# Feed-forward output path: moving PSUM evacuation of the F tiles to the Scalar engine and the gate multiply to GpSimd for all but the last batch

A Trainium2 kernel in raw Bass, reviewed for correctness before it was run.

## The reference

~~~python
import numpy as np
import jax
import jax.numpy as jnp
def _softmax(x, axis=-1):
    return jax.nn.softmax(x, axis=axis)
def _gelu(x):
    return jax.nn.gelu(x, approximate=True)
def _silu(x):
    return jax.nn.silu(x)
def _sigmoid(x):
    return jax.nn.sigmoid(x)
def _layernorm(x, axis=-1, eps=1e-05):
    m = jnp.mean(x, axis=axis, keepdims=True)
    v = jnp.var(x, axis=axis, keepdims=True)
    return (x - m) / jnp.sqrt(v + eps)
def _scatter_add(tgt, idx, src, axis=0):
    return tgt.at[idx].add(src)
def _segment_sum(src, seg, n):
    return jax.ops.segment_sum(src, seg, n)
kernel_name = 'mk_adaln_d1_jaxref_r8_ed65a6'
def setup_inputs(seed: int=0):
    np.random.seed(seed)
    _w = jnp.asarray
    def _L0_attn_setup():
        import jax, jax.numpy as jnp
        import numpy as np
        H = 512
        D = H // 4
        key = jax.random.key(seed)
        k1, k2, k3, k4, k5 = jax.random.split(key, 5)
        x = jax.random.normal(k1, (4, 512, H), dtype=jnp.float32)
        s_in = 1.0 / np.sqrt(H)
        Wqkv = jax.random.normal(k2, (H, 3 * D), dtype=jnp.float32) * s_in
        bqkv = jax.random.normal(k3, (3 * D,), dtype=jnp.float32) * 0.01
        Wo = jax.random.normal(k4, (D, H), dtype=jnp.float32) * (1.0 / np.sqrt(D))
        bo = jax.random.normal(k5, (H,), dtype=jnp.float32) * 0.01
        return {'x': x, 'Wqkv': Wqkv, 'bqkv': bqkv, 'Wo': Wo, 'bo': bo}
    _L0_attn_in = _L0_attn_setup()
    def _L0_ffn_setup():
        import jax, jax.numpy as jnp
        import numpy as np
        NUM_EXPERTS = 4
        HIDDEN = 512
        RANK = 8
        ALPHA = 8.0
        SCALE = ALPHA / RANK
        key = jax.random.key(seed)
        ks = jax.random.split(key, 6)
        B, T, H, E, R = (4, 512, HIDDEN, NUM_EXPERTS, RANK)
        x = jax.random.normal(ks[0], (B, T, H), dtype=jnp.float32)
        W_up = jax.random.normal(ks[1], (H, H), dtype=jnp.float32) / np.sqrt(H)
        gate_w = jax.random.normal(ks[2], (E, H), dtype=jnp.float32) / np.sqrt(H)
        expert_bias = jnp.zeros((E,), dtype=jnp.float32)
        lora_A = jax.random.normal(ks[3], (E, R, H), dtype=jnp.float32) / np.sqrt(H)
        lora_B = jax.random.normal(ks[4], (E, H, R), dtype=jnp.float32) * 0.01
        return {'x': x, 'W_up': W_up, 'gate_w': gate_w, 'expert_bias': expert_bias, 'lora_A': lora_A, 'lora_B': lora_B}
    _L0_ffn_in = _L0_ffn_setup()
    _L0_c = _w((lambda *s: np.random.randn(*s).astype(np.float32) * 0.05)(4, 512))
    _L0_wmod = _w((lambda *s: np.random.randn(*s).astype(np.float32) * 0.05)(512, 6 * 512) * 512 ** (-0.5))
    _d = {'L0_attn_x': _L0_attn_in['x'], 'L0_attn_Wqkv': _L0_attn_in['Wqkv'], 'L0_attn_bqkv': _L0_attn_in['bqkv'], 'L0_attn_Wo': _L0_attn_in['Wo'], 'L0_attn_bo': _L0_attn_in['bo'], 'L0_ffn_W_up': _L0_ffn_in['W_up'], 'L0_ffn_gate_w': _L0_ffn_in['gate_w'], 'L0_ffn_expert_bias': _L0_ffn_in['expert_bias'], 'L0_ffn_lora_A': _L0_ffn_in['lora_A'], 'L0_ffn_lora_B': _L0_ffn_in['lora_B'], 'L0_c': _L0_c, 'L0_wmod': _L0_wmod}
    _x0 = _d['L0_attn_x']
    _d['L0_attn_x'] = jax.random.normal(jax.random.fold_in(jax.random.key(seed), 1), (4, 512, 512), dtype=_x0.dtype)
    del _x0
    return _d
def reference(L0_attn_x, L0_attn_Wqkv, L0_attn_bqkv, L0_attn_Wo, L0_attn_bo, L0_ffn_W_up, L0_ffn_gate_w, L0_ffn_expert_bias, L0_ffn_lora_A, L0_ffn_lora_B, L0_c, L0_wmod):
    def _L0_attn_ref(x, Wqkv, bqkv, Wo, bo):
        import jax, jax.numpy as jnp
        import numpy as np
        H = 512
        D = H // 4
        B, S, C = x.shape
        d = C // 4
        qkv = jnp.einsum('bsc,cf->bsf', x, Wqkv) + bqkv
        qkv = qkv.reshape(B, S, 3, d)
        q, k, v = (qkv[:, :, 0], qkv[:, :, 1], qkv[:, :, 2])
        scale = 1.0 / jnp.sqrt(jnp.float32(d)).astype(x.dtype)
        attn = jnp.einsum('bqd,bkd->bqk', q, k) * scale
        attn = jax.nn.softmax(attn, axis=-1)
        out = jnp.einsum('bqk,bkd->bqd', attn, v)
        return jnp.einsum('bqd,dc->bqc', out, Wo) + bo
    def _L0_ffn_ref(x, W_up, gate_w, expert_bias, lora_A, lora_B):
        import jax, jax.numpy as jnp
        import numpy as np
        NUM_EXPERTS = 4
        HIDDEN = 512
        RANK = 8
        ALPHA = 8.0
        SCALE = ALPHA / RANK
        B, T, H = x.shape
        E = gate_w.shape[0]
        x_flat = x.reshape(-1, H)
        logits = x_flat @ gate_w.T + expert_bias
        top1 = jnp.argmax(logits, axis=-1)
        one_hot = jax.nn.one_hot(top1, E, dtype=x_flat.dtype)
        base_out = jnp.einsum('bth,oh->bto', x, W_up)
        z = jnp.einsum('nh,erh->ner', x_flat, lora_A)
        d = jnp.einsum('ner,ehr->neh', z, lora_B) * SCALE
        delta = jnp.einsum('neh,ne->nh', d, one_hot)
        return base_out + delta.reshape(B, T, H)
    x = L0_attn_x
    mod = (_silu(L0_c) @ L0_wmod).reshape(L0_c.shape[0], 6, 1, -1)
    sa, ca, ga, sb, cb, gb = (mod[:, 0], mod[:, 1], mod[:, 2], mod[:, 3], mod[:, 4], mod[:, 5])
    ga = (2 * (ga >= 0) - 1) * jnp.maximum(jnp.abs(ga), 0.25)
    gb = (2 * (gb >= 0) - 1) * jnp.maximum(jnp.abs(gb), 0.25)
    h = _layernorm(x, axis=-1) * (1 + ca) + sa
    x = x + ga * _L0_attn_ref(h, L0_attn_Wqkv, L0_attn_bqkv, L0_attn_Wo, L0_attn_bo)
    h = _layernorm(x, axis=-1) * (1 + cb) + sb
    x = x + gb * _L0_ffn_ref(h, L0_ffn_W_up, L0_ffn_gate_w, L0_ffn_expert_bias, L0_ffn_lora_A, L0_ffn_lora_B)
    return x
_drawn_inputs = setup_inputs
def setup_inputs(seed=0):
    import zlib
    import numpy as np
    out = dict(_drawn_inputs(seed))
    spreads = {'L0_ffn_expert_bias': (0.0, 0.8)}
    factors = {'L0_attn_Wqkv': 2.671,
     'L0_attn_bqkv': 8.0,
     'L0_attn_Wo': 2.689,
     'L0_attn_bo': 8.0,
     'L0_ffn_gate_w': 8.0,
     'L0_ffn_lora_A': 8.0,
     'L0_ffn_lora_B': 8.0}
    for name, (base, spread) in spreads.items():
        noise = np.random.default_rng([zlib.crc32(name.encode()), seed]).standard_normal(out[name].shape)
        drawn = base * np.exp(spread * noise) if base else spread * noise
        out[name] = jnp.asarray(drawn.astype(out[name].dtype))
    for name, factor in factors.items():
        out[name] = (out[name] * factor).astype(out[name].dtype)
    return out
~~~

## The kernel before

This version passed the check below.

Parts that the change does not touch are left out, as marked.

~~~python
from contextlib import ExitStack
import concourse.bass as bass
from concourse import mybir
ALU = mybir.AluOpType
ACT = mybir.ActivationFunctionType
AX_X = mybir.AxisListType.X
F32 = mybir.dt.float32
F32R = mybir.dt.float32r
P = 128
B = 4
T = 512
H = 512
D = 128
E = 4
R = 8
NT = T // P
NK = H // P
ER = E * R
GZ = E + ER
LAST = B - 1
LN_EPS = 1e-5
SCORE_SCALE = float(D) ** -0.5
GATE_FLOOR = 0.25
SEQ = ("ca", "sa", "ga", "sb", "cb", "gb")
SECTION = {"sa": 0, "ca": 1, "ga": 2, "sb": 3, "cb": 4, "gb": 5}
BY_POOL = {"ca": (0, 2), "sa": (0, 2), "ga": (0, 2), "sb": (0, 2), "cb": (0, 2), "gb": (0, 2)}
GATE_STEPS = 3
Z_STEPS = 6
ZROWS = 3 * ER
EQ_AT, FIRST_AT, ZM_AT = 160, 192, 256
def psum_plan():
# ... lines 32 to 50 left out
    for b in range(1, B):
        last = b == LAST
        steps = [("m", "S", b, t) for t in range(NT)] + [("m", "V", b), ("s", "F", b - 1, 0)]
        if not last:
# ... lines 55 to 77 left out
def adaln_block(nc: bass.Bass, x, wqkv, bqkv, wo, bo, wup, gate_w, expert_bias, lora_a, lora_b, c, wmod, out):
    place, earlier = psum_plan()
    with ExitStack() as ctx:
        def sb(name, shape, dt=F32):
            return ctx.enter_context(nc.sbuf_tensor(name, shape, dt))
        def sem(name):
            return ctx.enter_context(nc.semaphore(name))
        bank = [ctx.enter_context(nc.psum_tensor(f"bank{i}", [P, 512], F32)) for i in range(8)]
# ... lines 86 to 104 left out
        ga_bc = sb("ga_bc", [P, 2, H])
        gb_bc = sb("gb_bc", [P, 2, H])
        bo_bc = sb("bo_bc", [P, H])
        gabo = sb("gabo", [P, H])
# ... lines 109 to 145 left out
        zT = sb("zT", [P, T], F32R)
        f_gb = sb("f_gb", [P, 4, H])
        lora_b_rep = f_gb[:, 0, 0:NK * ZROWS].rearrange("p (k a z) -> p k a z", k=NK, a=3)
        fb_hi = f_gb[:, 1, :]
        stats = sb("stats", [P, 2, NT, 6])
        moments = sb("moments", [P, 2, NT, 2])
# ... lines 152 to 161 left out
        split_before = {"ga": "ca", "sb": "sa", "cb": "sb", "gb": "cb"}
        c_in, bqkv_in, wo_in, ga_rows_in, lora_b_in, bo_in, eb_in, wup_in = map(
            sem, ("c_in", "bqkv_in", "wo_in", "ga_rows_in", "lora_b_in", "bo_in", "eb_in", "wup_in"))
        mod_in = {s: sem(f"mod_in_{s}") for s in ("ga", "gb", "sb", "cb")}
        first_mod_in = {s: [sem(f"first_mod_in_{s}{kt}") for kt in range(NK)] for s in ("sa", "ca")}
        wqkv_in = [sem(f"wqkv_in{kt}") for kt in range(NK)]
        x0_in = [sem(f"x0_in{t}") for t in range(NT)]
        x_in = [sem(f"x_in{b}") for b in range(B)]
        ga_bc_in = [sem(f"ga_bc_in{i}") for i in range(2)]
        gb_bc_in = [sem(f"gb_bc_in{i}") for i in range(2)]
        gates_out = sem("gates_out")
        stored = sem("stored")
        last_out_ready = sem("last_out_ready")
        names = """
            const_ready pool_const eb_zero dve_const fold_ready silu_step cT_psum
            mod_hi mod_lo_dve mod_lo_pool mod_kt mod_row_ready modT_psum mod_sum_ready modT_ready
            sa_split_ready sb_split_ready gate_step gate_col_ready gate_row_psum gates_ready
            wqkv_hi_ready wqkv_lo_ready qb_row_psum qb_row_ready qb_col_psum qb_sum_ready qb_ready
            wup_hi_ready wup_lo_ready wo_ga_ready wo_hi_ready wo_lo_ready gabo_ready wupT_psum
            gateA_psum gzw_hi_ready gzw_lo_ready loraB_rep_ready loraB_psum lb_hi_ready lb_ready
            fb_psum fb_hi_ready fb_rows_ready gzb_psum gzb_sum_ready gz_bias_ready
            ln1_stats ln1_aggr ln1_var ln1_rstd xn1_ready x1T_psum h1_hi h1_lo
            qkv_psum qk_hi_ready qk_lo_ready vT_ready V_psum v_hi_ready v_lo_ready S_psum max_ready
            negmax_ready p_ready PT_psum pt_hi pt_lo O_psum o_hi_ready o_lo_ready inv_ready Y_psum
            xb_ready x2_ready ln2_stats ln2_aggr ln2_var ln2_rstd ln2_shift xn2_ready x2T_psum h2_hi
            h2_lo gz_psum gz_ready zl_psum z_step zsel_ready zst_ready zT_psum zT_ready F_psum
            f_gb_ready out_ready""".split()
        S = {n: sem(n) for n in names}
        def at(*name):
            return bank[place[name]]
        def emptied(kind, *of):
            b, i = (*of, 0, 0)[:2] if kind not in ("mod", "modT", "gate_row") else (0, 0)
            return {
                "cT": ("silu_step", 4), "gateA": ("gzw_lo_ready", 1), "loraB": ("lb_ready", 1),
                "wupT": ("wup_lo_ready", b + 1), "qb_row": ("qb_row_ready", 1), "qb_col": ("qb_sum_ready", 1),
                "fb": ("fb_rows_ready", 1), "gzb": ("gzb_sum_ready", 1),
                "x1T": ("h1_lo", NK * b + i + 1), "x2T": ("h2_lo", NK * b + i + 1),
                "qkv": ("vT_ready", b + 1) if i == 2 else ("qk_lo_ready", 2 * b + i + 1),
                "V": ("v_lo_ready", b + 1), "S": ("p_ready", NT * b + i + 1), "PT": ("pt_lo", NT * b + i + 1),
                "O": ("o_lo_ready", b + 1), "Y": ("x2_ready", NT * b + i + 1),
                "gz": ("gz_ready", b + 1), "zl": ("zst_ready", 2 * b + 2), "zT": ("zT_ready", b + 1),
                "F": ("f_gb_ready", NT * b + i + 1),
                "mod": ("mod_row_ready", SEQ.index(of[0]) + 1 if kind == "mod" else 0),
                "modT": ("mod_sum_ready", SEQ.index(of[0]) + 1 if kind == "modT" else 0),
                "gate_row": ("gates_ready", ("ga", "gb").index(of[0]) + 1 if kind == "gate_row" else 0),
            }[kind]
        gates_dram = nc.dram_tensor("gates_dram", (2, B, H), F32).ap()
        def lo_by_pool(n, kt):
            return sum(len([k for k in BY_POOL[s] if i < n or k < kt]) for i, s in enumerate(SEQ[:n + 1]))
        def lo_by_dve(n, kt):
            return NK * n + kt - lo_by_pool(n, kt)
        wmod_v = wmod.rearrange("(k p) (s n) -> s p k n", p=P, n=H)
        x_v = x.rearrange("b (t p) h -> b p t h", p=P)
        out_v = out.rearrange("b (t p) h -> b p t h", p=P)
        block = ctx.enter_context(nc.Block())
        @block.sync
        def _(sp):
            def load_first(s):
                for kt in range(NK):
                    sp.dma_start(raw[s][:, kt, :], wmod_v[SECTION[s]][:, kt, :]).then_inc(first_mod_in[s][kt], 16)
            def wait_split(s):
                n = SEQ.index(s) + 1
                sp.wait_ge(S["mod_hi"], NK * n)
                sp.wait_ge(S["mod_lo_dve"], lo_by_dve(n, 0))
                sp.wait_ge(S["mod_lo_pool"], lo_by_pool(n, 0))
            def write_gate(i):
                sp.wait_ge(S["gates_ready"], i + 1)
                sp.dma_start(gates_dram[i], gates[:, i, :]).then_inc(gates_out, 16)
                sp.wait_ge(gates_out, 16 * (i + 1))
            def spread_gate(i, b):
# ... lines 232 to 234 left out
                if b >= 2 and i == 1:
                    sp.wait_ge(S["f_gb_ready"], NT * (b - 1))
                to, ready = ((ga_bc, ga_bc_in), (gb_bc, gb_bc_in))[i]
                sp.dma_start(to[:, b % 2, :], gates_dram[i, b].partition_broadcast(P)).then_inc(ready[b % 2], 16)
            sp.dma_start(c_row[:], c).then_inc(c_in, 16)
# ... lines 240 to 276 left out
            for b in range(B):
                if b + 2 < B:
                    spread_gate(0, b + 2)
                for t in range(NT) if b < LAST else (0, 2, 1, 3):
                    if b == LAST and t >= 2:
                        sp.wait_ge(last_out_ready, t - 1)
                    else:
                        sp.wait_ge(S["out_ready"], NT * b + t + 1)
                    sp.dma_start(out_v[b, :, t, :], xs[:, b, t, :]).then_inc(stored, 16)
                if b + 2 < B:
# ... lines 287 to 289 left out
        def _(pe):
# ... lines 291 to 429 left out
            def last_x2_transposes():
                b = LAST
                for t in range(NT):
                    pe.wait_ge(S["xn2_ready"], NT * b + t + 1)
# ... lines 434 to 474 left out
            def lora_up(b, t):
# ... lines 476 to 480 left out
                nc.tensor.matmul(at("F", b, t)[:], zT[:, t * P:(t + 1) * P], lbw[:], start=False,
                                 stop=True).then_inc(S["F_psum"], 1)
            def gate_transposes():
                dst = open_bank("gateA")
# ... lines 485 to 570 left out
            for b in range(1, B):
                last = b == LAST
                scores(b)
                v_transposes(b)
# ... lines 575 to 593 left out
                if not last:
# ... lines 595 to 597 left out
                    gate_and_lora_a(b)
            b = LAST
            last_x2_transposes()
            gate_and_lora_a(b)
# ... lines 602 to 613 left out
        def _(act):
            def h1_high(b, kts=range(NK)):
                for kt in kts:
# ... lines 617 to 619 left out
                    if b and kt == 0:
                        act.wait_ge(S["qkv_psum"], 3 * b)
                    nc.scalar.activation(h1hi[:, kt, :], at("x1T", b, kt)[:], ACT.Copy,
                                         scale=modT["ca"][:, kt, b:b + 1]).then_inc(S["h1_hi"], 1)
            def mod_high(s, kts=range(NK)):
                n = SEQ.index(s)
                for kt in kts:
# ... lines 627 to 630 left out
                    if s in split_before:
                        act.wait_ge(S["mod_kt"], NK * SEQ.index(split_before[s]) + kt + 1)
                    nc.scalar.activation(mod_split[s][0][:, kt, :], raw[s][:, kt, :], ACT.Copy).then_inc(S["mod_hi"], 1)
            def mod_row_evacuate(s):
                n = SEQ.index(s)
                act.wait_ge(S["mod_kt"], NK * (n + 1))
                if n >= 2:
                    act.wait_ge(S["modT_psum"], n - 1)
                nc.scalar.activation(mod_row[:, n % 2, :], at("mod", s)[0:2 * B, :], ACT.Copy).then_inc(S["mod_row_ready"], 1)
            def gate_rows_evacuate(s):
                i = ("ga", "gb").index(s)
                act.wait_ge(S["gate_row_psum"], i + 1)
                nc.scalar.activation(gates[:, i, :], at("gate_row", s)[0:B, :], ACT.Copy).then_inc(S["gates_ready"], 1)
            def qkv_evacuate(b):
                for j in range(2):
# ... lines 646 to 657 left out
            def v_evacuate(b):
# ... lines 659 to 661 left out
                nc.scalar.activation(v_hi[:].rearrange("p t d -> p (t d)"), at("V", b)[:],
                                     ACT.Copy).then_inc(S["v_hi_ready"], 1)
            def softmax(b, tiles):
                for t in tiles:
# ... lines 666 to 672 left out
            def pt_high(b, tiles=range(NT)):
                for t in tiles:
# ... lines 675 to 680 left out
                    nc.scalar.activation(phi[:, :, t * P:(t + 1) * P],
                                         at("PT", b, t)[:].rearrange("p (k q) -> p k q", k=NT),
                                         ACT.Copy).then_inc(S["pt_hi"], 1)
            def o_high(b):
                act.wait_ge(S["O_psum"], b + 1)
                if b:
                    act.wait_ge(S["Y_psum"], NT * b)
                nc.scalar.activation(o_hi[:], at("O", b)[:], ACT.Copy).then_inc(S["o_hi_ready"], 1)
            def ln2_normalise(b, tiles=range(NT)):
                for t in tiles:
                    act.wait_ge(S["ln2_shift"], NT * b + t + 1)
# ... lines 692 to 695 left out
            def h2_high(b):
                for kt in range(NK):
                    act.wait_ge(S["x2T_psum"], NK * b + kt + 1)
                    if kt == 0:
                        if b:
                            act.wait_ge(S["F_psum"], NT * b)
                        else:
                            act.wait_ge(S["modT_ready"], 2)
                            act.wait_ge(S["mod_kt"], NK * len(SEQ))
                    nc.scalar.activation(h2hi[:, kt, :], at("x2T", b, kt)[:], ACT.Copy,
                                         scale=modT["cb"][:, kt, b:b + 1]).then_inc(S["h2_hi"], 1)
            def wo_high(b):
                act.wait_ge(S["wo_ga_ready"], b + 1)
                if b:
                    act.wait_ge(S["Y_psum"], NT * b)
                nc.scalar.activation(wo_hi[:], wo_ga[:], ACT.Copy).then_inc(S["wo_hi_ready"], 1)
            def gz_evacuate(b):
                act.wait_ge(S["gz_psum"], b + 1)
                if b:
                    act.wait_ge(S["zl_psum"], b)
                else:
                    act.wait_ge(S["gz_bias_ready"], 1)
                nc.scalar.activation(gz[:], at("gz", b)[0:2 * GZ, :], ACT.Identity,
                                     bias=gz_bias[:, b:b + 1]).then_inc(S["gz_ready"], 1)
            def zT_evacuate(b):
                act.wait_ge(S["zT_psum"], b + 1)
                if b:
                    act.wait_ge(S["F_psum"], NT * b)
                nc.scalar.activation(zT[:], at("zT", b)[:], ACT.Copy).then_inc(S["zT_ready"], 1)
            def wup_high(kts):
                for kt in kts:
                    act.wait_ge(S["wupT_psum"], kt + 1)
                    nc.scalar.activation(wup_hi[:, kt, :], at("wupT", kt)[:], ACT.Copy).then_inc(S["wup_hi_ready"], 1)
            act.wait_ge(S["cT_psum"], 1)
            nc.scalar.activation(silu_tmp[:, 0, :], at("cT")[:, 0:NK * B], ACT.Exp, scale=-1.0).then_inc(S["silu_step"], 1)
            mod_high("ca")
            mod_row_evacuate("ca")
            for kt in range(NK):
                act.wait_ge(wqkv_in[kt], 16)
                nc.scalar.activation(wqkv_hi[:, kt, :], raw["wqkv"][:, kt, 0:3 * D], ACT.Copy).then_inc(S["wqkv_hi_ready"], 1)
            h1_high(0)
            mod_high("sa")
            mod_high("ga", (0, 1))
            mod_row_evacuate("sa")
            mod_high("ga", (2, 3))
            mod_high("sb")
            act.wait_ge(S["qb_row_psum"], 1)
            nc.scalar.activation(qb_row[:], at("qb_row")[0:2 * B, 0:3 * D], ACT.Copy).then_inc(S["qb_row_ready"], 1)
            qkv_evacuate(0)
            mod_row_evacuate("ga")
            softmax(0, (0, 1, 2))
            v_evacuate(0)
            softmax(0, (3,))
            gate_rows_evacuate("ga")
            h1_high(1, (0, 1))
            pt_high(0, (0, 1))
# ... lines 752 to 754 left out
            nc.scalar.activation(gzw[:, :, 0, :], at("gateA")[:, 0:NK * GZ].rearrange("p (k g) -> p k g", k=NK),
                                 ACT.Copy).then_inc(S["gzw_hi_ready"], 1)
            act.wait_ge(S["loraB_psum"], 1)
            nc.scalar.activation(lbw[0:ZROWS, :], at("loraB")[0:ZROWS, :], ACT.Copy).then_inc(S["lb_hi_ready"], 1)
            mod_row_evacuate("sb")
            wo_high(0)
            mod_high("cb", (0, 1))
            o_high(0)
            mod_high("cb", (2, 3))
            mod_row_evacuate("cb")
            wup_high((0, 1))
            mod_high("gb")
            ln2_normalise(0, (0, 1))
            mod_row_evacuate("gb")
            ln2_normalise(0, (2, 3))
            wo_high(1)
            wup_high((2, 3))
            h2_high(0)
            gate_rows_evacuate("gb")
            qkv_evacuate(1)
            act.wait_ge(S["fb_psum"], 1)
            nc.scalar.activation(fb_hi[ZROWS:P, :].bitcast(F32R), at("fb")[ZROWS:P, :], ACT.Copy).then_inc(S["fb_hi_ready"], 1)
            gz_evacuate(0)
            for b in range(1, B):
                last = b == LAST
                softmax(b, (0, 1, 2))
                v_evacuate(b)
                softmax(b, (3,))
                if not last:
                    h1_high(b + 1)
                pt_high(b)
                o_high(b)
                zT_evacuate(b - 1)
                ln2_normalise(b)
                if not last:
                    wo_high(b + 1)
                h2_high(b)
                if not last:
                    qkv_evacuate(b + 1)
                gz_evacuate(b)
            zT_evacuate(LAST)
        @block.vector
        def _(dve):
            def ln1_stats(b, tiles):
                for t in tiles:
                    if b == 0:
                        dve.wait_ge(x0_in[t], 16)
                    elif t == 0:
                        dve.wait_ge(x_in[b], 16)
                        dve.wait_ge(S["xn1_ready"], NT * b)
                    nc.vector.bn_stats(stats[:, 0, t, :], xs[:, b, t, :]).then_inc(S["ln1_stats"], 1)
            def ln1_moments(b):
                for t in range(NT):
                    dve.wait_ge(S["ln1_stats"], NT * b + t + 1)
                    nc.vector.bn_aggr(moments[:, 0, t, :], stats[:, 0, t, :]).then_inc(S["ln1_aggr"], 1)
                dve.wait_ge(S["ln1_aggr"], NT * (b + 1))
                nc.vector.tensor_scalar(var_eps[:, 0, :], moments[:, 0, :, 1], LN_EPS, None,
                                        ALU.add).then_inc(S["ln1_var"], 1)
            def first_ln1_aggregate(t):
                dve.wait_ge(S["ln1_stats"], t + 1)
# ... lines 815 to 819 left out
            def first_ln1_normalise(tiles):
                for t in tiles:
                    dve.wait_ge(S["ln1_rstd"], t + 1)
                    nc.vector.tensor_scalar(xn1[:, t, :], xs[:, 0, t, :], moments[:, 0, t, 0:1], rstd[:, 0, t:t + 1],
                                            ALU.subtract, ALU.mult).then_inc(S["xn1_ready"], 1)
            def mod_low(s, kts):
                n = SEQ.index(s)
# ... lines 827 to 857 left out
            def gate_columns(s):
                i = ("ga", "gb").index(s)
                raw_gate = mod_sums(s)
                if i:
                    dve.wait_ge(S["gate_col_ready"], 1)
                nc.vector.scalar_tensor_tensor(gate_tmp[:, 0, :], raw_gate, -1.0, raw_gate, ALU.mult,
                                               ALU.max).then_inc(S["gate_step"], 1)
                nc.vector.tensor_scalar(gate_tmp[:, 1, :], raw_gate, 0.0, 2.0, ALU.is_ge,
                                        ALU.mult).then_inc(S["gate_step"], 1)
                dve.wait_ge(S["gate_step"], GATE_STEPS * i + 2)
                nc.vector.tensor_scalar(gate_tmp[:, 2, :], gate_tmp[:, 0, :], GATE_FLOOR, None,
                                        ALU.max).then_inc(S["gate_step"], 1)
                dve.wait_ge(S["gate_step"], GATE_STEPS * (i + 1))
                nc.vector.scalar_tensor_tensor(gate_col[:, i].rearrange("p k b -> p (k b)"), gate_tmp[:, 1, :], -1.0,
                                               gate_tmp[:, 2, :], ALU.add, ALU.mult).then_inc(S["gate_col_ready"], 1)
            def qkv_shift():
                dve.wait_ge(S["qb_col_psum"], 1)
# ... lines 875 to 888 left out
            def ffn_shift_rows():
                dve.wait_ge(S["fb_hi_ready"], 1)
                dve.wait_ge(S["pool_const"], 3)
                nc.vector.scalar_tensor_tensor(lbw[ZROWS:P, :], fb_hi[ZROWS:P, :], low_rows[ZROWS:P, :],
                                               at("fb")[ZROWS:P, :], ALU.mult, ALU.subtract).then_inc(S["fb_rows_ready"], 1)
            def h1_low(b, kts=range(NK)):
                for kt in kts:
                    dve.wait_ge(S["h1_hi"], NK * b + kt + 1)
                    nc.vector.scalar_tensor_tensor(h1lo[:, kt, :], at("x1T", b, kt)[:], modT["ca"][:, kt, b:b + 1],
                                                   h1hi[:, kt, :].bitcast(F32), ALU.mult,
                                                   ALU.subtract).then_inc(S["h1_lo"], 1)
            def h2_low(b):
                for kt in range(NK):
                    dve.wait_ge(S["h2_hi"], NK * b + kt + 1)
                    nc.vector.scalar_tensor_tensor(h2lo[:, kt, :], at("x2T", b, kt)[:], modT["cb"][:, kt, b:b + 1],
                                                   h2hi[:, kt, :].bitcast(F32), ALU.mult,
                                                   ALU.subtract).then_inc(S["h2_lo"], 1)
            def qk_low(b):
# ... lines 907 to 916 left out
            def maxima(b):
                for t in range(NT):
# ... lines 919 to 921 left out
                    nc.vector.tensor_scalar(neg_max[:, t:t + 1], row_max[:, t:t + 1], -SCORE_SCALE, None,
                                            ALU.mult).then_inc(S["negmax_ready"], 1)
            def pt_low(b, tiles=range(NT)):
                for t in tiles:
# ... lines 926 to 936 left out
            def residual(b, t):
# ... lines 938 to 941 left out
                nc.vector.scalar_tensor_tensor(xs[:, b, t, :], at("Y", b, t)[:], row_inv[:, t:t + 1],
                                               xs[:, b, t, :], ALU.mult, ALU.add).then_inc(S["x2_ready"], 1)
            def ln2_moments(b, t):
                if b and t == 0:
# ... lines 946 to 953 left out
            def choose_expert(b):
# ... lines 955 to 964 left out
                dve.wait_ge(S["z_step"], done + 2)
                nc.vector.tensor_tensor(first, equal, first_wins[:], ALU.mult).then_inc(S["z_step"], 1)
                dve.wait_ge(S["z_step"], done + 3)
                nc.vector.reduce_max(z_max[:, 1, :], first, AX_X).then_inc(S["z_step"], 1)
                dve.wait_ge(S["z_step"], done + 4)
                nc.vector.tensor_tensor(z_arg[:], first, z_max[:, 1, :].unsqueeze(2).to_broadcast([P, NT, E]),
                                        ALU.is_equal).then_inc(S["z_step"], 1)
                dve.wait_ge(S["z_step"], done + 5)
                nc.vector.tensor_tensor(zm.rearrange("p t (e r) -> p t e r", e=E),
                                        zl[:, :, E:GZ].rearrange("p t (e r) -> p t e r", e=E),
                                        z_arg[:].unsqueeze(3).to_broadcast([P, NT, E, R]),
                                        ALU.mult).then_inc(S["z_step"], 1)
                if b:
                    dve.wait_ge(S["zT_psum"], b)
                else:
                    dve.wait_ge(S["pool_const"], 2)
                shifts = zst[:, :, ZROWS:ZROWS + 4 * B].bitcast(F32).rearrange("p t (k b) -> p t k b", k=4)
                nc.vector.memset(shifts[:, :, :, b], -1.0).then_inc(S["zsel_ready"], 1)
                if b:
                    nc.vector.memset(shifts[:, :, :, b - 1], 0.0).then_inc(S["zsel_ready"], 1)
                dve.wait_ge(S["z_step"], done + 6)
                twice = zst[:, :, 0:4 * ER].rearrange("p t (a s z) -> p t a s z", a=2, s=2)[:, :, :, 0, :]
                nc.vector.tensor_copy(twice, zm.unsqueeze(2).to_broadcast([P, NT, 2, ER])).then_inc(S["zst_ready"], 1)
                dve.wait_ge(S["zst_ready"], 2 * b + 1)
                nc.vector.tensor_tensor(zst[:, :, ER:2 * ER], zm, zst[:, :, 0:ER].bitcast(F32),
                                        ALU.subtract).then_inc(S["zst_ready"], 1)
            def gate_ffn(b, t):
                n = NT * b + t
                dve.wait_ge(S["F_psum"], n + 1)
                if t == 0:
                    dve.wait_ge(gb_bc_in[b % 2], 16 * (b // 2 + 1))
                if n >= 4:
                    dve.wait_ge(S["out_ready"], n - 3)
                nc.vector.tensor_tensor(f_gb[:, n % 4, :], at("F", b, t)[:], gb_bc[:, b % 2, :],
                                        ALU.mult).then_inc(S["f_gb_ready"], 1)
            def wup_low(kts):
                for kt in kts:
                    dve.wait_ge(S["wup_hi_ready"], kt + 1)
                    nc.vector.tensor_tensor(wup_lo[:, kt, :], at("wupT", kt)[:], wup_hi[:, kt, :].bitcast(F32),
                                            ALU.subtract).then_inc(S["wup_lo_ready"], 1)
            nc.vector.memset(neg_half[:], -0.5).then_inc(S["dve_const"], 1)
            for e in range(E):
                nc.vector.memset(first_wins[:, :, e], float(E - e)).then_inc(S["dve_const"], 1)
            nc.vector.memset(eb_col[:], 0.0).then_inc(S["eb_zero"], 1)
            dve.wait_ge(S["const_ready"], 2)
            nc.vector.tensor_tensor(fold[:], ident[0:2 * GZ, 0:GZ], ident[0:2 * GZ, GZ:2 * GZ],
                                    ALU.add).then_inc(S["fold_ready"], 1)
            dve.wait_ge(S["silu_step"], 1)
            nc.vector.tensor_scalar(silu_tmp[:, 1, :], silu_tmp[:, 0, :], 1.0, None, ALU.add).then_inc(S["silu_step"], 1)
            dve.wait_ge(S["silu_step"], 2)
            nc.vector.reciprocal(silu_tmp[:, 2, :], silu_tmp[:, 1, :]).then_inc(S["silu_step"], 1)
            dve.wait_ge(S["silu_step"], 3)
            nc.vector.tensor_tensor(silu_tmp[:, 0, :], at("cT")[:, 0:NK * B], silu_tmp[:, 2, :], ALU.mult).then_inc(S["silu_step"], 1)
            silu = silu_tmp[:, 0, :].rearrange("p (k b) -> p k b", k=NK)
            dve.wait_ge(S["silu_step"], 4)
            nc.vector.tensor_copy(silu_split[:, :, 0, :], silu).then_inc(S["silu_step"], 1)
            dve.wait_ge(S["silu_step"], 5)
            nc.vector.tensor_tensor(silu_split[:, :, 1, :], silu, silu_split[:, :, 0, :].bitcast(F32),
                                    ALU.subtract).then_inc(S["silu_step"], 1)
# ... lines 1024 to 1079 left out
            scale_columns("cb")
            mod_low("gb", (1, 3))
            wup_low((2, 3))
            gate_columns("gb")
            ln1_stats(2, (0, 1, 2, 3))
            ln1_moments(2)
            h2_low(0)
            qk_low(1)
            ffn_shift_rows()
            gate_shift()
            for b in range(1, B):
                last = b == LAST
                maxima(b)
                v_low(b)
                if not last:
                    h1_low(b + 1)
                pt_low(b)
                choose_expert(b - 1)
                inverse_sums(b)
                if b + 2 < B:
                    ln1_stats(b + 2, (0, 1))
                o_low(b)
                residual(b, 0)
                ln2_moments(b, 0)
                residual(b, 1)
                ln2_moments(b, 1)
                gate_ffn(b - 1, 0)
                residual(b, 2)
                ln2_moments(b, 2)
                gate_ffn(b - 1, 1)
                residual(b, 3)
                ln2_moments(b, 3)
                gate_ffn(b - 1, 2)
                if b + 2 < B:
                    ln1_stats(b + 2, (2, 3))
                    ln1_moments(b + 2)
                gate_ffn(b - 1, 3)
                h2_low(b)
                if not last:
                    qk_low(b + 1)
            choose_expert(LAST)
            gate_ffn(LAST, 0)
            gate_ffn(LAST, 1)
            for t in (2, 3):
                gate_ffn(LAST, t)
                n = NT * LAST + t
                dve.wait_ge(S["f_gb_ready"], n + 1)
                nc.vector.tensor_tensor(xs[:, LAST, t, :], xs[:, LAST, t, :], f_gb[:, n % 4, :],
                                        ALU.add).then_inc(last_out_ready, 1)
        @block.gpsimd
        def _(pool):
            def ln1_deviation(b):
                pool.wait_ge(S["ln1_var"], NT + b)
                nc.gpsimd.tensor_tensor(rstd[:, 0, :], var_eps[:, 0, :], neg_half[:], ALU.pow).then_inc(S["ln1_rstd"], 1)
            def first_ln1_deviation(t):
                pool.wait_ge(S["ln1_var"], t + 1)
                if t == 0:
                    pool.wait_ge(S["dve_const"], 1)
                nc.gpsimd.tensor_tensor(rstd[:, 0, t:t + 1], var_eps[:, 0, t:t + 1], neg_half[:, 0:1],
                                        ALU.pow).then_inc(S["ln1_rstd"], 1)
            def ln1_normalise(b):
                pool.wait_ge(S["ln1_rstd"], NT + b)
                pool.wait_ge(S["x1T_psum"], NK * b)
                for t in range(NT):
                    nc.gpsimd.tensor_scalar(xn1[:, t, :], xs[:, b, t, :], moments[:, 0, t, 0:1], rstd[:, 0, t:t + 1],
                                            ALU.subtract, ALU.mult).then_inc(S["xn1_ready"], 1)
            def output_weights(b):
                pool.wait_ge(ga_bc_in[b % 2], 16 * (b // 2 + 1))
                if b == 0:
                    pool.wait_ge(wo_in, 16)
                    pool.wait_ge(bo_in, 16)
                else:
                    pool.wait_ge(S["wo_hi_ready"], b)
                    pool.wait_ge(S["wo_lo_ready"], b)
                nc.gpsimd.tensor_tensor(wo_ga[:], wo_raw[:], ga_bc[:, b % 2, :], ALU.mult).then_inc(S["wo_ga_ready"], 1)
                if b:
                    pool.wait_ge(S["xb_ready"], NT * b)
                nc.gpsimd.tensor_tensor(gabo[:], bo_bc[:], ga_bc[:, b % 2, :], ALU.mult).then_inc(S["gabo_ready"], 1)
            def split_output_weights(b):
                pool.wait_ge(S["wo_hi_ready"], b + 1)
                nc.gpsimd.tensor_tensor(wo_lo[:], wo_ga[:], wo_hi[:].bitcast(F32), ALU.subtract).then_inc(S["wo_lo_ready"], 1)
            def add_output_bias(b, tiles=range(NT)):
                pool.wait_ge(S["gabo_ready"], b + 1)
                pool.wait_ge(S["xn1_ready"], NT * (b + 1))
                for t in tiles:
                    nc.gpsimd.tensor_tensor(xs[:, b, t, :], xs[:, b, t, :], gabo[:], ALU.add).then_inc(S["xb_ready"], 1)
            def ln2_deviation(b, tiles):
                for t in tiles:
                    n = NT * b + t + 1
                    pool.wait_ge(S["ln2_var"], n)
                    if b:
                        pool.wait_ge(S["xn2_ready"], NT * b)
                    nc.gpsimd.tensor_tensor(rstd[:, 1, t:t + 1], var_eps[:, 1, t:t + 1], neg_half[:, 0:1],
                                            ALU.pow).then_inc(S["ln2_rstd"], 1)
                    pool.wait_ge(S["ln2_rstd"], n)
                    nc.gpsimd.tensor_scalar(shift[:, t:t + 1], moments[:, 1, t, 0:1], rstd[:, 1, t:t + 1], -1.0,
                                            ALU.mult, ALU.mult).then_inc(S["ln2_shift"], 1)
            def mod_low(s, kts):
                n = SEQ.index(s)
                for kt in kts:
                    pool.wait_ge(S["mod_hi"], NK * n + kt + 1)
                    nc.gpsimd.tensor_tensor(mod_split[s][1][:, kt, :], raw[s][:, kt, :],
                                            mod_split[s][0][:, kt, :].bitcast(F32), ALU.subtract).then_inc(S["mod_lo_pool"], 1)
            def wqkv_low(kt):
                pool.wait_ge(S["wqkv_hi_ready"], kt + 1)
                nc.gpsimd.tensor_tensor(wqkv_lo[:, kt, :], raw["wqkv"][:, kt, 0:3 * D], wqkv_hi[:, kt, :].bitcast(F32),
                                        ALU.subtract).then_inc(S["wqkv_lo_ready"], 1)
            def outputs(b, tiles):
                for t in tiles:
                    n = NT * b + t
                    pool.wait_ge(S["f_gb_ready"], n + 1)
                    nc.gpsimd.tensor_tensor(xs[:, b, t, :], xs[:, b, t, :], f_gb[:, n % 4, :], ALU.add).then_inc(S["out_ready"], 1)
            nc.gpsimd.memset(ident[:], 0.0).then_inc(S["const_ready"], 1)
            pool.wait_ge(S["const_ready"], 1)
            nc.gpsimd.affine_select(out=ident[:], in_=ident[:], compare_op=ALU.not_equal, fill=1.0, base=0,
                                    pattern=[[-1, P]], channel_multiplier=1).then_inc(S["const_ready"], 1)
            nc.gpsimd.memset(low_rows[:], 1.0).then_inc(S["const_ready"], 1)
            mod_low("ca", BY_POOL["ca"])
            for t in range(NT):
                first_ln1_deviation(t)
            for kt in range(NK):
                wqkv_low(kt)
            mod_low("sa", BY_POOL["sa"])
            nc.gpsimd.memset(sb_wide[:].bitcast(F32), 0.0).then_inc(S["pool_const"], 1)
            nc.gpsimd.memset(zst[:].bitcast(F32), 0.0).then_inc(S["pool_const"], 1)
            pool.wait_ge(S["const_ready"], 3)
            nc.gpsimd.affine_select(out=low_rows[:], in_=low_rows[:], compare_op=ALU.is_ge, fill=0.0,
                                    base=-(ZROWS + 2 * B), pattern=[[0, 1]], channel_multiplier=1).then_inc(S["pool_const"], 1)
            mod_low("ga", BY_POOL["ga"])
            ln1_deviation(1)
            mod_low("sb", BY_POOL["sb"])
            ln1_normalise(1)
            output_weights(0)
            add_output_bias(0, (0, 1))
            split_output_weights(0)
            add_output_bias(0, (2, 3))
            mod_low("cb", BY_POOL["cb"])
# ... lines 1217 to 1222 left out
            for b in range(1, B):
                last = b == LAST
                add_output_bias(b)
                if not last:
# ... lines 1227 to 1235 left out
                if b + 2 < B:
                    ln1_deviation(b + 2)
                    ln1_normalise(b + 2)
            outputs(LAST, (0, 1))
_INS = ["L0_attn_x", "L0_attn_Wqkv", "L0_attn_bqkv", "L0_attn_Wo", "L0_attn_bo", "L0_ffn_W_up", "L0_ffn_gate_w",
        "L0_ffn_expert_bias", "L0_ffn_lora_A", "L0_ffn_lora_B", "L0_c", "L0_wmod"]
def kernel(**inputs):
# ... lines 1243 to 1247 left out
    for name in _INS:
        a = _np.ascontiguousarray(inputs[name])
        arrays[f"in_{name}_dram"] = a
        args.append(nc.dram_tensor(f"in_{name}_dram", a.shape, mybir.dt.from_np(a.dtype), kind="ExternalInput").ap())
    out = nc.dram_tensor("out_0_dram", (B, T, H), F32, kind="ExternalOutput").ap()
# ... lines 1253 to 1256 left out
~~~

## The change

The Vector engine is relieved of the FFN gating for batches 0 to 2. The Scalar engine now copies each F tile out of PSUM into `f_gb` (`take_ffn`, counted by a new semaphore `F_taken`). GpSimd then multiplies the tile by `gb_bc` in place before adding it to `xs`. The last batch keeps the short Vector path (`gate_last_ffn`), and F banks are handed back to the PE as soon as the Scalar copy is done.

~~~diff
--- before.py
+++ after.py
@@ -184,9 +184,9 @@
             qkv_psum qk_hi_ready qk_lo_ready vT_ready V_psum v_hi_ready v_lo_ready S_psum max_ready
             negmax_ready p_ready PT_psum pt_hi pt_lo O_psum o_hi_ready o_lo_ready inv_ready Y_psum
             xb_ready x2_ready ln2_stats ln2_aggr ln2_var ln2_rstd ln2_shift xn2_ready x2T_psum h2_hi
             h2_lo gz_psum gz_ready zl_psum z_step zsel_ready zst_ready zT_psum zT_ready F_psum
-            f_gb_ready out_ready""".split()
+            F_taken f_gb_ready out_ready""".split()
         S = {n: sem(n) for n in names}
         def at(*name):
             return bank[place[name]]
         def emptied(kind, *of):
@@ -199,9 +199,9 @@
                 "qkv": ("vT_ready", b + 1) if i == 2 else ("qk_lo_ready", 2 * b + i + 1),
                 "V": ("v_lo_ready", b + 1), "S": ("p_ready", NT * b + i + 1), "PT": ("pt_lo", NT * b + i + 1),
                 "O": ("o_lo_ready", b + 1), "Y": ("x2_ready", NT * b + i + 1),
                 "gz": ("gz_ready", b + 1), "zl": ("zst_ready", 2 * b + 2), "zT": ("zT_ready", b + 1),
-                "F": ("f_gb_ready", NT * b + i + 1),
+                "F": ("F_taken", NT * b + i + 1),
                 "mod": ("mod_row_ready", SEQ.index(of[0]) + 1 if kind == "mod" else 0),
                 "modT": ("mod_sum_ready", SEQ.index(of[0]) + 1 if kind == "modT" else 0),
                 "gate_row": ("gates_ready", ("ga", "gb").index(of[0]) + 1 if kind == "gate_row" else 0),
             }[kind]
@@ -721,8 +721,14 @@
                 act.wait_ge(S["zT_psum"], b + 1)
                 if b:
                     act.wait_ge(S["F_psum"], NT * b)
                 nc.scalar.activation(zT[:], at("zT", b)[:], ACT.Copy).then_inc(S["zT_ready"], 1)
+            def take_ffn(b, t):
+                n = NT * b + t
+                act.wait_ge(S["F_psum"], n + 1)
+                if n >= 4:
+                    act.wait_ge(S["out_ready"], n - 3)
+                nc.scalar.activation(f_gb[:, n % 4, :], at("F", b, t)[:], ACT.Copy).then_inc(S["F_taken"], 1)
             def wup_high(kts):
                 for kt in kts:
                     act.wait_ge(S["wupT_psum"], kt + 1)
                     nc.scalar.activation(wup_hi[:, kt, :], at("wupT", kt)[:], ACT.Copy).then_inc(S["wup_hi_ready"], 1)
@@ -784,9 +790,15 @@
                     h1_high(b + 1)
                 pt_high(b)
                 o_high(b)
                 zT_evacuate(b - 1)
-                ln2_normalise(b)
+                take_ffn(b - 1, 0)
+                take_ffn(b - 1, 1)
+                ln2_normalise(b, (0,))
+                take_ffn(b - 1, 2)
+                ln2_normalise(b, (1, 2))
+                take_ffn(b - 1, 3)
+                ln2_normalise(b, (3,))
                 if not last:
                     wo_high(b + 1)
                 h2_high(b)
                 if not last:
@@ -987,15 +999,14 @@
                 nc.vector.tensor_copy(twice, zm.unsqueeze(2).to_broadcast([P, NT, 2, ER])).then_inc(S["zst_ready"], 1)
                 dve.wait_ge(S["zst_ready"], 2 * b + 1)
                 nc.vector.tensor_tensor(zst[:, :, ER:2 * ER], zm, zst[:, :, 0:ER].bitcast(F32),
                                         ALU.subtract).then_inc(S["zst_ready"], 1)
-            def gate_ffn(b, t):
-                n = NT * b + t
+            def gate_last_ffn(t):
+                b, n = LAST, NT * LAST + t
                 dve.wait_ge(S["F_psum"], n + 1)
                 if t == 0:
                     dve.wait_ge(gb_bc_in[b % 2], 16 * (b // 2 + 1))
-                if n >= 4:
-                    dve.wait_ge(S["out_ready"], n - 3)
+                dve.wait_ge(S["out_ready"], n - 3)
                 nc.vector.tensor_tensor(f_gb[:, n % 4, :], at("F", b, t)[:], gb_bc[:, b % 2, :],
                                         ALU.mult).then_inc(S["f_gb_ready"], 1)
             def wup_low(kts):
                 for kt in kts:
@@ -1102,27 +1113,23 @@
                 residual(b, 0)
                 ln2_moments(b, 0)
                 residual(b, 1)
                 ln2_moments(b, 1)
-                gate_ffn(b - 1, 0)
                 residual(b, 2)
                 ln2_moments(b, 2)
-                gate_ffn(b - 1, 1)
                 residual(b, 3)
                 ln2_moments(b, 3)
-                gate_ffn(b - 1, 2)
                 if b + 2 < B:
                     ln1_stats(b + 2, (2, 3))
                     ln1_moments(b + 2)
-                gate_ffn(b - 1, 3)
                 h2_low(b)
                 if not last:
                     qk_low(b + 1)
             choose_expert(LAST)
-            gate_ffn(LAST, 0)
-            gate_ffn(LAST, 1)
+            gate_last_ffn(0)
+            gate_last_ffn(1)
             for t in (2, 3):
-                gate_ffn(LAST, t)
+                gate_last_ffn(t)
                 n = NT * LAST + t
                 dve.wait_ge(S["f_gb_ready"], n + 1)
                 nc.vector.tensor_tensor(xs[:, LAST, t, :], xs[:, LAST, t, :], f_gb[:, n % 4, :],
                                         ALU.add).then_inc(last_out_ready, 1)
@@ -1186,8 +1193,14 @@
                                         ALU.subtract).then_inc(S["wqkv_lo_ready"], 1)
             def outputs(b, tiles):
                 for t in tiles:
                     n = NT * b + t
+                    if b < LAST:
+                        pool.wait_ge(S["F_taken"], n + 1)
+                        if t == 0:
+                            pool.wait_ge(gb_bc_in[b % 2], 16 * (b // 2 + 1))
+                        nc.gpsimd.tensor_tensor(f_gb[:, n % 4, :], f_gb[:, n % 4, :], gb_bc[:, b % 2, :],
+                                                ALU.mult).then_inc(S["f_gb_ready"], 1)
                     pool.wait_ge(S["f_gb_ready"], n + 1)
                     nc.gpsimd.tensor_tensor(xs[:, b, t, :], xs[:, b, t, :], f_gb[:, n % 4, :], ALU.add).then_inc(S["out_ready"], 1)
             nc.gpsimd.memset(ident[:], 0.0).then_inc(S["const_ready"], 1)
             pool.wait_ge(S["const_ready"], 1)
~~~

## The check

The check is the build for the chip, then a run in the instruction-level simulator with its race detector on. The run must end, and the outputs must be finite and agree with the reference within bounds. The ways it can end:

A. it passes
B. a data race: two accesses to the same memory (SBUF, PSUM or DRAM) that nothing orders, a PSUM bank conflict among them
C. a semaphore race: a wait that different increments can meet, or an increment or clear that is not ordered with a wait and can change what the wait sees
D. deadlock or hang: instructions wait on each other for ever, whether the build finds the cycle, the simulator stops, or the run times out
E. NaN or inf turns up in an output or on the way
F. wrong values: finite, but they differ from the reference by more than the check allows
G. a read of memory that was never written or still holds another tile's data, or an access out of bounds
H. the build refuses the kernel: no space, an operand or instruction that the hardware rules do not allow, or a check of the builder such as low-precision accumulation
I. the chip stops the program with an error

## The review, before the run

**`f_gb_ready` (highest risk).** It used to be raised by the Vector engine alone. Now GpSimd raises it for n = 0..11 in `outputs`, and the Vector engine raises it for n = 12..15 in `gate_last_ffn`. GpSimd also waits on it for its own multiply: `pool.wait_ge(S["f_gb_ready"], n + 1)`. That wait is sound only if no Vector increment can arrive before GpSimd's twelfth.

The Vector engine's first increment (n = 12) waits for three things:
- `F_psum` ≥ 13.
- `gb_bc_in[1]` ≥ 32. Its DMA waited for `f_gb_ready` ≥ 8.
- `out_ready` ≥ n - 3 = 9, which proves GpSimd is done with n = 0..8 only.

Nothing visible names n = 9, 10 or 11. The Scalar engine's `take_ffn(2, 3)` waits for `out_ready` ≥ 8, which is weaker. `F_taken` = 12 shows that the copy ran, not the multiply.

The remaining link is GpSimd program order through `ln2_deviation(3, 3)`, then xn2, the transposes, gz, expert choice, zT and F(3,0). It covers only outputs placed before that deviation. The earlier Vector order ran `gate_ffn(b - 1, 2)` and `gate_ffn(b - 1, 3)` after `ln2_moments(b, 3)`. So `outputs(2, 3)`, and probably `outputs(2, 2)`, very likely follow it in the omitted lines.

Concretely, with 11 GpSimd increments done and multiply n = 11 in flight, the Vector increment for n = 12 makes the count 12. GpSimd's wait for 12 then passes, and the add may read an unfinished `f_gb[:, 3, :]`. In real time the long expert-choice chain probably hides this, but no semaphore orders it. Elsewhere the kernel splits two such counters: `mod_lo_dve`/`mod_lo_pool` and `out_ready`/`last_out_ready`.

**Later waits on the same counter.** The Vector waits for 15 and 16 need all 12 GpSimd increments plus the matching Vector ones, so their values cannot be met early.

**`F_taken`.** It reaches 4 × 3 = 12. `emptied("F", LAST, t)` would ask for 13..16, which never comes. This hangs if the plan gives an F(LAST, t) bank to any later step, for example the last four F tiles sharing fewer than four side banks. The plan is partly hidden. F(LAST) closes the PE program, so separate banks are likely but not shown.

**`f_gb` slots.** `take_ffn` waits for `out_ready` ≥ n - 3, the add that freed the slot. `gate_last_ffn` does the same. Safe.

**Early aliases `lora_b_rep` (slot 0) and `fb_hi` (slot 1).** The Scalar write waits for `F_psum`. `lora_up` reads all of `lbw`, so the PE must already wait for `fb_rows_ready`, which follows the Vector read of `fb_hi`. Safe.

**`gb_bc`.** GpSimd waits for `gb_bc_in[b % 2]` at t = 0: 16, 16, then 32. The reload waits for `f_gb_ready` ≥ NT·(b-1), now raised by the actual reader. Safe.

**PSUM F banks.** The Scalar copy waits for `F_psum` ≥ n + 1, and the next occupant waits for `F_taken`. Safe for batches 0..2.

**Lost Vector ordering.** `h2_low(b)` no longer follows a Vector wait on `F_psum`. But `h2_high` waits for `F_psum` ≥ NT·b at kt = 0, and `h2_low` waits for `h2_hi`. Safe.

**Deadlock in the Scalar interleaving.** The takes need the PE's F tiles, earlier takes and Vector residuals, none of which need this batch's `ln2_normalise`. Each GpSimd output placed ahead of a deviation appears to have its take ahead of the matching normalise. The `out_ready` waits refer to the previous batch. No cycle found.

**Numerics and resources.** An fp32 copy followed by an fp32 multiply gives the same result. GpSimd touches only SBUF. One more semaphore makes roughly 137, under the 256 on the core, of which some are reserved.

Least trust: the shared `f_gb_ready` at the handover from batch 2 on GpSimd to batch 3 on the Vector engine.

A 0.20, B 0.05, C 0.59, D 0.12, E 0.01, F 0.02, G 0.005, H 0.005, I 0.00
Forecast: C.

## The result

The version failed with a semaphore race.

~~~text
SemaphoreRace: DVE (I-2523) increments semaphore 235:f_gb_ready from 12 to 13 and is not ordered after Pool (I-2793)'s wait for it >= 11, which can be met by Pool (I-2791) (incremented it to 11) and also by this update: on hardware the wait may pass after either.
~~~

## The repair

A later version passed the same check. Against the failing version:

~~~diff
--- before.py
+++ after.py
@@ -179,19 +179,19 @@
             wqkv_hi_ready wqkv_lo_ready qb_row_psum qb_row_ready qb_col_psum qb_sum_ready qb_ready
             wup_hi_ready wup_lo_ready wo_ga_ready wo_hi_ready wo_lo_ready gabo_ready wupT_psum
             gateA_psum gzw_hi_ready gzw_lo_ready loraB_rep_ready loraB_psum lb_hi_ready lb_ready
             fb_psum fb_hi_ready fb_rows_ready gzb_psum gzb_sum_ready gz_bias_ready
             ln1_stats ln1_aggr ln1_var ln1_rstd xn1_ready x1T_psum h1_hi h1_lo
             qkv_psum qk_hi_ready qk_lo_ready vT_ready V_psum v_hi_ready v_lo_ready S_psum max_ready
             negmax_ready p_ready PT_psum pt_hi pt_lo O_psum o_hi_ready o_lo_ready inv_ready Y_psum
             xb_ready x2_ready ln2_stats ln2_aggr ln2_var ln2_rstd ln2_shift xn2_ready x2T_psum h2_hi
             h2_lo gz_psum gz_ready zl_psum z_step zsel_ready zst_ready zT_psum zT_ready F_psum
-            F_taken f_gb_ready out_ready""".split()
+            F_taken f_gb_ready last_f_gb_ready out_ready""".split()
         S = {n: sem(n) for n in names}
         def at(*name):
             return bank[place[name]]
         def emptied(kind, *of):
             b, i = (*of, 0, 0)[:2] if kind not in ("mod", "modT", "gate_row") else (0, 0)
             return {
                 "cT": ("silu_step", 4), "gateA": ("gzw_lo_ready", 1), "loraB": ("lb_ready", 1),
                 "wupT": ("wup_lo_ready", b + 1), "qb_row": ("qb_row_ready", 1), "qb_col": ("qb_sum_ready", 1),
                 "fb": ("fb_rows_ready", 1), "gzb": ("gzb_sum_ready", 1),
@@ -1001,19 +1001,19 @@
                 nc.vector.tensor_tensor(zst[:, :, ER:2 * ER], zm, zst[:, :, 0:ER].bitcast(F32),
                                         ALU.subtract).then_inc(S["zst_ready"], 1)
             def gate_last_ffn(t):
                 b, n = LAST, NT * LAST + t
                 dve.wait_ge(S["F_psum"], n + 1)
                 if t == 0:
                     dve.wait_ge(gb_bc_in[b % 2], 16 * (b // 2 + 1))
                 dve.wait_ge(S["out_ready"], n - 3)
                 nc.vector.tensor_tensor(f_gb[:, n % 4, :], at("F", b, t)[:], gb_bc[:, b % 2, :],
-                                        ALU.mult).then_inc(S["f_gb_ready"], 1)
+                                        ALU.mult).then_inc(S["last_f_gb_ready"], 1)
             def wup_low(kts):
                 for kt in kts:
                     dve.wait_ge(S["wup_hi_ready"], kt + 1)
                     nc.vector.tensor_tensor(wup_lo[:, kt, :], at("wupT", kt)[:], wup_hi[:, kt, :].bitcast(F32),
                                             ALU.subtract).then_inc(S["wup_lo_ready"], 1)
             nc.vector.memset(neg_half[:], -0.5).then_inc(S["dve_const"], 1)
             for e in range(E):
                 nc.vector.memset(first_wins[:, :, e], float(E - e)).then_inc(S["dve_const"], 1)
             nc.vector.memset(eb_col[:], 0.0).then_inc(S["eb_zero"], 1)
@@ -1124,19 +1124,19 @@
                 h2_low(b)
                 if not last:
                     qk_low(b + 1)
             choose_expert(LAST)
             gate_last_ffn(0)
             gate_last_ffn(1)
             for t in (2, 3):
                 gate_last_ffn(t)
                 n = NT * LAST + t
-                dve.wait_ge(S["f_gb_ready"], n + 1)
+                dve.wait_ge(S["last_f_gb_ready"], t + 1)
                 nc.vector.tensor_tensor(xs[:, LAST, t, :], xs[:, LAST, t, :], f_gb[:, n % 4, :],
                                         ALU.add).then_inc(last_out_ready, 1)
         @block.gpsimd
         def _(pool):
             def ln1_deviation(b):
                 pool.wait_ge(S["ln1_var"], NT + b)
                 nc.gpsimd.tensor_tensor(rstd[:, 0, :], var_eps[:, 0, :], neg_half[:], ALU.pow).then_inc(S["ln1_rstd"], 1)
             def first_ln1_deviation(t):
                 pool.wait_ge(S["ln1_var"], t + 1)
@@ -1194,19 +1194,21 @@
             def outputs(b, tiles):
                 for t in tiles:
                     n = NT * b + t
                     if b < LAST:
                         pool.wait_ge(S["F_taken"], n + 1)
                         if t == 0:
                             pool.wait_ge(gb_bc_in[b % 2], 16 * (b // 2 + 1))
                         nc.gpsimd.tensor_tensor(f_gb[:, n % 4, :], f_gb[:, n % 4, :], gb_bc[:, b % 2, :],
                                                 ALU.mult).then_inc(S["f_gb_ready"], 1)
-                    pool.wait_ge(S["f_gb_ready"], n + 1)
+                        pool.wait_ge(S["f_gb_ready"], n + 1)
+                    else:
+                        pool.wait_ge(S["last_f_gb_ready"], t + 1)
                     nc.gpsimd.tensor_tensor(xs[:, b, t, :], xs[:, b, t, :], f_gb[:, n % 4, :], ALU.add).then_inc(S["out_ready"], 1)
             nc.gpsimd.memset(ident[:], 0.0).then_inc(S["const_ready"], 1)
             pool.wait_ge(S["const_ready"], 1)
             nc.gpsimd.affine_select(out=ident[:], in_=ident[:], compare_op=ALU.not_equal, fill=1.0, base=0,
                                     pattern=[[-1, P]], channel_multiplier=1).then_inc(S["const_ready"], 1)
             nc.gpsimd.memset(low_rows[:], 1.0).then_inc(S["const_ready"], 1)
             mod_low("ca", BY_POOL["ca"])
             for t in range(NT):
                 first_ln1_deviation(t)
~~~

## Which parts matter

Each of these was run through the same check:

- only the part of the repair at lines 188 to 188 (from `F_taken f_gb_ready out_ready""".split()`) of the failing version: failed with a semaphore race, as before
- the repair without its part at lines 1010 to 1010 (from `ALU.mult).then_inc(S["f_gb_ready"], 1)`) of the failing version: failed with a semaphore race, as before
- the repair without its part at lines 1133 to 1133 (from `dve.wait_ge(S["f_gb_ready"], n + 1)`) of the failing version: deadlocked ("DeadlockException: Deadlock detected! / simulate(): machine quiescent with 6 timeline(s) still parked — deadlock: /   core 0 I-153: parked on SemWait { wait: SyncWait { sync_type: semaphore, id: 138, ant_name: Some("last_out_ready"), wait_mode: sem_ge_imm, wait_value: Some(1), wait_reg: None }, receive_overhead_ns: 0 }")
- the repair without its part at lines 1203 to 1203 (from `pool.wait_ge(S["f_gb_ready"], n + 1)`) of the failing version: deadlocked ("DeadlockException: Deadlock detected! / simulate(): machine quiescent with 7 timeline(s) still parked — deadlock: /   core 0 I-151: parked on SemWait { wait: SyncWait { sync_type: semaphore, id: 237, ant_name: Some("out_ready"), wait_mode: sem_ge_imm, wait_value: Some(13), wait_reg: None }, receive_overhead_ns: 0 }")

## Why

The fault is one counter, `f_gb_ready`, raised by two engines with no full ordering at the handover. Before the change only the Vector engine raised it, in `gate_ffn`. After it, GpSimd raises it in `outputs` for batches 0 to 2 (n = 0 to 11, twelve increments). The Vector engine then raises it four times in `gate_last_ffn` (n = 12 to 15).

GpSimd also waits on it between its own multiply and add: `pool.wait_ge(S["f_gb_ready"], n + 1)`.

The tool's numbers can be counted out. A wait for 11 has n = 10, which is batch 2, t = 2. I-2791, which raised the count to 11, is that tile's multiply, and I-2793 belongs to the wait before its add. The step from 12 to 13 follows all twelve GpSimd increments, so I-2523 is the Vector engine's first, `gate_last_ffn(0)` with n = 12.

That instruction waits for `dve.wait_ge(S["out_ready"], n - 3)`, which is 9. Nine adds prove tiles n = 0 to 8 only. Its other two waits name `F_psum` and `gb_bc_in`; the DMA behind the latter waited for `f_gb_ready` ≥ 8. No visible line ties it to n = 10, and the tool found no ordering.

So with ten GpSimd increments done and the n = 10 multiply in flight, the Vector increment could make the count 11. The wait would then pass without the multiply it stands for. In the simulated run the order came out right (12 to 13); the checker objected to what was permitted.

The repair gives the Vector engine its own counter, `last_f_gb_ready`. The line that removes the race is `ALU.mult).then_inc(S["last_f_gb_ready"], 1)`: `f_gb_ready` then has GpSimd as its only producer. The repair without that part failed with the semaphore race as before. The declaration alone also failed as before; it only makes the name available.

The two wait changes follow from the new counter, because `f_gb_ready` now stops at 12.

- **Vector wait left old.** In code order the Vector engine runs `gate_last_ffn(2)`, waits for `f_gb_ready` ≥ 15, and only then issues the add that raises `last_out_ready`. The wait never ends. The sync engine parks at `sp.wait_ge(last_out_ready, t - 1)` with t = 2, the value 1 in the tool's message.
- **GpSimd wait left old.** `outputs(LAST, (0, 1))` waits for `f_gb_ready` ≥ 13 ahead of the add that raises `out_ready`. The sync engine stays parked on `out_ready` ≥ 13, its first store of the last batch.

With all parts in place, the Vector wait asks for 3 and 4 and GpSimd's last-batch wait asks for 1 and 2, all on a counter only the Vector engine raises. This is a cure: each of the two counters now has one producer. `F_taken`, `take_ffn` and the Scalar interleaving are untouched by the repair, and the repaired version passed with them.

A smaller alternative would be to make the Vector engine wait for `out_ready` ≥ 12 before `gate_last_ffn(0)` (not run). It would order the handover at the price of some overlap.

The evidence does not settle whether the waits for 10 and 12 were unordered too. The tool names one pair, and the GpSimd batch loop is partly left out.

## On a chip

The tool says the wait may pass early on hardware, but harm to the output is not shown. The wait stands between two GpSimd instructions on the same partitions, and the Trainium skill's GPSIMD Engine Reference describes stale reads only for partitions that a different core wrote; it does not say that the same-partition case is safe without the wait. By the code, the Vector increment must also first get through the last batch's expert choice, so an early pass would need GpSimd to run very late.

## The review in hindsight

The review forecast C and named the right place. The deciding step was arithmetic: "`out_ready` ≥ n - 3 = 9, which proves GpSimd is done with n = 0..8 only", followed by the search for any other link to n = 9, 10 or 11.

Its worked case was n = 11 with a wait for 12, and n = 10 was only "probably" exposed. The tool named n = 10 with a wait for 11. The mechanism is the same, and the part of the GpSimd loop that fixes the order was left out of the printed code.

The evidence does not settle one consequence, which the review hedged. "the add may read an unfinished `f_gb[:, 3, :]`" is stated without noting that multiply and add both run on GpSimd over the same partitions, so a bad value on a chip does not follow directly from the early wait.

The open worry that `F_taken` stops at 12 and might hang is closed by the repaired version: it leaves that counter as it was and passes.

## What to carry to other kernels

When work moves from one engine to another for only some trips of a loop, list who increments each counter in every trip. If two engines raise one semaphore, each increment by the second must be ordered after every wait that the first engine's increments alone were meant to satisfy, or after all the increments that such a wait counts; a slot-reuse wait such as n - 3 covers only part of them. Giving each producer its own semaphore cured the race here, but producer and waiters must move together: leaving either wait on the old counter deadlocked.
